# A change to a kernel

A Trainium2 kernel in raw Bass. Each change is traced through the code before it is run; then its result is given, and at the end why.

## The inputs

From the reference program:

~~~python
kernel_name = 'mk_gps_d1_gnn_r32_4b149e'
~~~

The reference program's inputs, by name, type and shape:

~~~text
x: float32 [3125, 256]
src: int32 [53125]
dst: int32 [53125]
edge_type_400: int32 [53125]
L0_gnn_rel1: float32 [400, 256]
L0_gnn_W_in1: float32 [256, 256]
L0_gnn_W_out1: float32 [256, 256]
L0_gnn_W_loop1: float32 [256, 256]
L0_gnn_b1: float32 [256]
L0_gnn_rel2: float32 [400, 256]
L0_gnn_W_in2: float32 [256, 256]
L0_gnn_W_out2: float32 [256, 256]
L0_gnn_W_loop2: float32 [256, 256]
L0_gnn_b2: float32 [256]
L0_gnn_res: float32 [1]
L0_gnn_mu_w: float32 [256, 256]
L0_gnn_mu_b: float32 [256]
L0_mix_Wq: float32 [4, 256, 256]
L0_mix_Wk: float32 [4, 256, 256]
L0_mix_Wv: float32 [4, 256, 256]
L0_mix_Wo: float32 [4, 256, 256]
L0_mix_bo: float32 [4, 256]
L0_mix_ln1_g: float32 [4, 256]
L0_mix_ln1_b: float32 [4, 256]
L0_mix_W1: float32 [4, 256, 1024]
L0_mix_b1: float32 [4, 1024]
L0_mix_W2: float32 [4, 1024, 256]
L0_mix_b2: float32 [4, 256]
L0_mix_ln2_g: float32 [4, 256]
L0_mix_ln2_b: float32 [4, 256]
L0_ffn_sW1: float32 [256, 256]
L0_ffn_sb1: float32 [256]
L0_ffn_sW2: float32 [256, 128]
L0_ffn_sb2: float32 [128]
L0_ffn_sW3: float32 [128, 256]
L0_ffn_sb3: float32 [256]
L0_ffn_eW1: float32 [4, 256, 128]
L0_ffn_eb1: float32 [4, 128]
L0_ffn_eW2: float32 [4, 128, 64]
L0_ffn_eb2: float32 [4, 64]
L0_ffn_eW3: float32 [4, 64, 256]
L0_ffn_eb3: float32 [4, 256]
L0_ffn_gW: float32 [256, 4]
L0_ffn_gb: float32 [4]
~~~

## The kernel

This version passes the check below. Parts that the changes do not touch are left out, as marked.

~~~python
from contextlib import ExitStack
import numpy as np
import concourse.bass as bass
from concourse import mybir
F32 = mybir.dt.float32
I32 = mybir.dt.int32
ALU = mybir.AluOpType
ACT = mybir.ActivationFunctionType
AX = mybir.AxisListType.X
ds = bass.ds
P = 128
D = 256
KC = D // P
T = 125
EP = P
GT = 5
# ... lines 17 to 21 left out
RING = 8
SLOTS = 4
UNIT = 2
WIN = 8
BLOCK = 4
CUT = 112
# ... lines 28 to 32 left out
def build(nc, io, out):
    N = io["x"].shape[0]
    E = io["src"].shape[0]
    L, _, FF = io["L0_mix_W1"].shape
    FC = FF // P
    NT = N // T
    NG = NT // GT
# ... lines 40 to 43 left out
    GL = 2
# ... lines 45 to 49 left out
        for gi in range(NG):
# ... lines 51 to 55 left out
    RU, UW, BU = RING // UNIT, WIN // UNIT, BLOCK // UNIT
    UNITS, WINS = STEPS2 // UNIT, STEPS2 // WIN
    assert all(n % UNIT == 0 for n in STEPS_FRONT + STEPS_JOINT + sum(STEPS_GROUP, ())) and RING == WIN
    SCH = STEPS // 2
# ... lines 60 to 63 left out
    NX = io["L0_ffn_eW1"].shape[0]
    EH2 = io["L0_ffn_eW2"].shape[2]
    SCALE = float(DH) ** -0.25
    AW = D + 1
    PD_INDICES, PD_ROWS, PD_FALLS, PD_KEYS = 3, 10, 25, 46
    EARLY = 15
    PAIR_ROWS = max(r for r in range(1, P + 1) if (E - 1) % r == 0)
# ... lines 71 to 77 stand in the diff
    rel2_d = nc.dram_tensor("second_relation_rows", [STEPS2 // BLOCK, P, BLOCK * D], F32, kind="Internal").ap()
    def group_rows(t, gi):
        return t[ds(gi * (GT * T), GT * T), :].rearrange("(j p) d -> p j d", p=T)
    with ExitStack() as ctx:
        def sb(name, shape, dt=F32):
            return ctx.enter_context(nc.sbuf_tensor(name, shape, dt))
        def sem(name):
            return ctx.enter_context(nc.semaphore(name))
        def bank(name):
            return ctx.enter_context(nc.psum_tensor(name, [P, 512], F32))
        ps_seg = [bank("ps_seg0"), bank("ps_seg1")]
        ps_hid = [bank("ps_hid0"), bank("ps_hid1")]
# ... lines 90 to 94 left out
        ps_two, ps_turn = [ps_dn, ps_kv], [ps_x1, ps_x2]
        xres = sb("xres", [T, NT, D])
        qT_all = sb("qT_all", [P, NT, KC * T])
        accp = sb("acc", [P, 2 * NT, AW])
        acc = accp[0:T]
# ... lines 100 to 107 left out
        bo_b = sb("bo_b", [T, D])
# ... lines 109 to 125 left out
        xh = sb("xh", [T, GT, D])
        hT = sb("hT", [P, GT, KC, T])
        gT = sb("gT", [P, 2, FC, T])
# ... lines 129 to 134 left out
        qrow = sb("qrow", [T, GT, D])
# ... lines 136 to 146 left out
        stat = sb("stat", [T, GT, 6])
        mv = sb("mv", [T, GT, 2])
        var = sb("var", [T, GT])
        seed = sb("seed", [T, GT], I32)
        rstd = sb("rstd", [T, GT])
        tmp = sb("tmp", [T, GT])
# ... lines 153 to 184 left out
        first, tile_of, base, place, bad = (scratch(SCH, 4) for _ in range(5))
# ... lines 186 to 211 left out
        hT_all = qT_all
        gone = last_buf(NT)
        lg, gate, gex = (last_buf(NT, NX) for _ in range(3))
        beat, beat2 = (last_buf(NT, NX, NX) for _ in range(2))
        assert last_at[0] <= 2 * NT * AW
        sb1p, sb2p, eb1p = b1p[:, 0:KC], b1p[:, KC:KC + 1], b1p[:, KC + 1:KC + 1 + NX]
        eb2p = ln2p[0:EH2].rearrange("p m c -> p (m c)")
        gateb = sb("gateb", [T, NX])
        START = {}
        def counted(name, start=0):
            s = sem(name)
            START[id(s)] = start
            return s
# ... lines 225 to 241 left out
        s_r2st = [counted(f"second_relations_stored{h}", 16) for h in range(RING // BLOCK)]
        s_r2ld = [sem(f"second_relations_loaded{b}") for b in range(2 * RING // BLOCK)]
        s_claim = sem("slot_claimed")
        s_msg = counted("messages_ready", RU + 1)
        s_seg = counted("segments_done", RU)
        s_acc = counted("acc_added", 3)
# ... lines 248 to 253 left out
        s_gadd = counted("general_added", 1)
# ... lines 255 to 260 left out
        s_xr = sem("x_ready")
        s_ln = sem("norm_dve")
        s_xha = sem("front_xh_ready")
        s_tra = counted("front_xh_transposed", 2)
        s_hTa = counted("front_hT_ready", 1)
        s_kv = sem("kv_done")
        s_kve = counted("kv_copied", 1)
        s_q = counted("q_done", 2)
        s_qe = counted("q_copied", 1)
# ... lines 270 to 276 left out
        s_ctx = counted("context_done", 1)
        s_cacc = counted("context_added", 1)
# ... lines 279 to 282 left out
        s_qtr = counted("q_transposed", 1)
        s_qTe = counted("qT_copied", 1)
# ... lines 285 to 289 left out
        s_ao = counted("attention_done", 1)
        s_xa = counted("x_attention_added", 1)
        s_xh = sem("xh_ready")
        s_tr = counted("xh_transposed", GT)
        s_hT = counted("hT_ready", 1)
        s_b2 = sem("ffn_bias_added")
        s_up = sem("hidden_done")
        s_gel = counted("gelu_done", 2)
        s_fo = counted("ffn_done", 1)
        s_xf = counted("x_ffn_added", 1)
# ... lines 300 to 302 left out
        s_sc = sem("sums_scaled")
        s_dtr = counted("dense_transposed", SLOTS)
        s_dT = counted("dense_T_ready", 1)
        s_dy = counted("dense_product_done", 2)
        s_db = counted("dense_biased", 2)
        s_dt = sem("dense_tanh")
# ... lines 309 to 328 stand in the diff
        s_e1 = sem("last_hidden1_done")
        s_e1a = counted("last_hidden1_ready", 1)
        s_e2 = sem("last_hidden2_done")
        s_e2a = counted("last_hidden2_ready", 1)
        s_eo = counted("experts_done", 1)
        s_ez = counted("row_combined", 1)
        block = ctx.enter_context(nc.Block())
        class Chain:
            def __init__(self, eng, s, base=0):
                self.eng, self.s, self.base, self.n = eng, s, base, 0
            def __call__(self, ins):
                ins.then_inc(self.s, 1)
                self.n += 1
            def wait(self):
                self.eng.wait_ge(self.s, self.base + self.n)
        def hold(eng, s, value):
            eng.wait_ge(s, value)
            eng.sem_inc(s_claim, 1)
        def inv_sqrt(dve, chain, variance, v, bits, y, t, between=lambda: None):
            chain(dve.tensor_scalar(v, variance, EPS, None, ALU.add))
            chain.wait()
            chain(dve.tensor_scalar(bits, v.bitcast(I32), 1, None, ALU.arith_shift_right))
            chain.wait()
            chain(dve.tensor_scalar(y.bitcast(I32), bits, -1.0, RSQRT_SEED, ALU.mult, ALU.add))
            for newton in range(3):
                if newton == 1:
                    between()
                chain.wait()
                chain(dve.scalar_tensor_tensor(t, y, -0.5, v, ALU.mult, ALU.mult))
                chain.wait()
                chain(dve.tensor_tensor(t, t, y, ALU.mult))
                chain.wait()
                chain(dve.scalar_tensor_tensor(y, t, 1.5, y, ALU.add, ALU.mult))
        def norm_stats(dve, chain, rows, between=lambda: None):
# ... lines 363 to 372 left out
        INV_STEPS = 3 + 9
        NORM_STEPS = 2 * GT + INV_STEPS
# ... lines 375 to 386 left out
        def transpose_rows(pe, dst, rows):
            for c in range(KC):
                ins = pe.transpose(dst[:, c * T:(c + 1) * T], rows[:, c * P:(c + 1) * P], ident[0:T, 0:T])
            return ins
        def pair(j):
            return j // 2 * 2, min(j // 2 * 2 + 2, GT)
        def columns(v):
            return v.rearrange("(c p) -> p c", p=P)
        MOVED = 2 * 16
        def rows_of(w):
            return w.rearrange("(c p) n -> p c n", p=P)
# ... lines 398 to 403 stand in the diff
                for j in range(1, AHEAD + 1):
                    tile(it * AHEAD + j, j, False, False)
            for t in range((NT - 2) // AHEAD * AHEAD + 1, NT):
                tile(t, t, False, t)
# ... lines 408 to 411 left out
        def marks(lay, gi):
            n = STEPS_GROUP[lay][gi] // UNIT
            if lay < L - 1:
# ... lines 415 to 440 left out
        mu_w, sW1, sW2, gW = (last_w(n, KC) for n in ("mu", "sW1", "sW2", "gW"))
# ... lines 442 to 445 left out
        def x_rows(gi):
            return xres[:, ds(gi * GT, GT), :]
        def x_row(t):
            return xres[:, ds(t, 1), :].rearrange("p o d -> p (o d)")
        def over_rows(b):
            return b[:, :].unsqueeze(1).broadcast_to([T, GT, D])
        def e2T_of(e):
            return e2T[:, e // 2, e % 2, :]
        def at_tile(b, t):
            return b[:, ds(t, 1), :].rearrange("p o n -> p (o n)")
# ... lines 456 to 461 left out
        def load_ln1(eng, lay):
            eng.dma_start(ln1p[:, 0, :], columns(io["L0_mix_ln1_g"][lay]),
                         allow_slow_non_contiguous=True).then_inc(s_wqkv, 16)
            eng.dma_start(ln1p[:, 1, :], columns(io["L0_mix_ln1_b"][lay]),
                         allow_slow_non_contiguous=True).then_inc(s_wqkv, 16)
# ... lines 467 to 472 left out
        def load_ln2(eng, lay):
            eng.dma_start(ln2p[:, 0, :], columns(io["L0_mix_ln2_g"][lay]),
                         allow_slow_non_contiguous=True).then_inc(s_ln2, 16)
            eng.dma_start(ln2p[:, 1, :], columns(io["L0_mix_ln2_b"][lay]),
                         allow_slow_non_contiguous=True).then_inc(s_ln2, 16)
        def load_b2(eng, lay):
            eng.dma_start(b2_b[:, :], io["L0_mix_b2"][lay].partition_broadcast(T)).then_inc(s_b2l, 16)
        def load_w1(eng, lay):
            eng.dma_start(w1, rows_of(io["L0_mix_W1"][lay])).then_inc(s_w1, 16)
            eng.dma_start(b1p[:, :], columns(io["L0_mix_b1"][lay]),
                         allow_slow_non_contiguous=True).then_inc(s_w1, 16)
# ... lines 484 to 504 left out
        def _(sp):
# ... lines 506 to 539 left out
            sp.dma_start(res_b[:, :], io["L0_gnn_res"].partition_broadcast(T)).then_inc(s_par, 16)
# ... lines 541 to 543 left out
            with sp.Fori(0, STEPS2 // RING) as it:
                for h in range(RING // BLOCK):
                    for u in range(h * BU, (h + 1) * BU):
                        sp.wait_ge(s_edge[u], it * (2 * 16 * UNIT) + 2 * 16 * UNIT)
                    sp.dma_start(rel2_d[ds(it * (RING // BLOCK) + h, 1)].rearrange("o p (s d) -> p (o s) d", d=D),
                                 rg[:, h * BLOCK:(h + 1) * BLOCK, D:]).then_inc(s_r2st[h], 16)
            sp.wait_ge(s_tr, DENSE_LAYER * NT + (DENSE_GROUP + 2) * GT)
            sp.wait_ge(s_qtr, ((DENSE_LAYER + 1) * NG + DENSE_GROUP - 1) * GT + 1)
# ... lines 552 to 554 left out
            for k in range(SLOTS):
                sp.wait_ge(s_h1[k], MOVED * (len(range(k, NT, SLOTS)) + 1))
            with sp.Fori(0, STEPS2 // (2 * RING)) as it:
                for b in range(len(s_r2ld)):
                    sp.wait_ge(s_msg, it * (2 * RU) + (UNITS + RU + 1 + (b + 1) * BU - 2 * RU))
                    sp.dma_start(rg2[:, b * BLOCK:(b + 1) * BLOCK, :].rearrange("p s d -> p (s d)"),
                                 rel2_d[ds(it * len(s_r2ld) + b, 1)].rearrange("o p n -> p (o n)")).then_inc(s_r2ld[b], 16)
            sp.wait_ge(s_tr, (L * NT + GT))
            dense_rows(1)
            for gi in range(NG):
                sp.wait_ge(s_ez, (gi + 1) * GT + 1)
                move(sp, group_rows(out, gi), x_rows(gi), s_out)
            sp.wait_ge(s_out, MOVED * NG)
        @block.gpsimd
        def _(pool):
# ... lines 570 to 579 left out
            pool.iota(iota_i, [[1, T]], base=0, channel_multiplier=0).then_inc(s_ppool, 1)
            pool.wait_ge(s_ppool, 1)
            pool.affine_select(out=ident[:, :], in_=ident[:, :], compare_op=ALU.not_equal, fill=1.0, base=0,
                               pattern=[[-1, P]], channel_multiplier=1)
            pool.affine_select(out=quad_first, in_=quad_first, compare_op=ALU.not_equal, fill=1.0, base=0,
# ... lines 585 to 589 left out
            pool.wait_ge(s_clr, 1)
            load_table(pool, 0, s_src)
            load_table(pool, 2, s_src)
            pool.memset(zeros[:, :], 0.0)
# ... lines 594 to 599 stand in the diff
                if g == 0:
                    pool.wait_ge(s_xn_st, MOVED * len(range(0, NG, 2)))
                    pool.wait_ge(s_xn_st2, MOVED * len(range(1, NG, 2)))
                    pool.wait_ge(s_rel, 32)
                else:
                    for k in range(SLOTS):
                        pool.wait_ge(s_h1[k], MOVED * (len(range(k, NT, SLOTS)) + 1))
                for step in range(STEPS2):
                    k = step % RING
                    if step % UNIT == 0:
                        pool.wait_ge(s_seg, g * UNITS + step // UNIT + 1)
                    pool.indirect_dma_start(
                        xg[:, k, 0:D], None, rows, bass.IndirectOffsetOnAxis(ap=idx_tab[:, step, 0:1], axis=0))\
                        .then_inc(s_edge[k // UNIT], 16)
                    if g == 0:
                        if k % BLOCK == 0:
                            pool.wait_ge(s_r2st[k // BLOCK], step // RING * 16 + 16)
# ... lines 617 to 622 stand in the diff
                        with pool.Fori(0, GHT) as i:
                            n = i + (g * 2 + half) * GHT
                            hold(pool, s_gadd, n * NT + 1)
                            for t, name in ((gsrc, "src"), (gtype, "edge_type_400"), (gdst, "dst")):
                                pool.dma_start(t, io[name][ds(i * T + half * SPLIT * T, T)].rearrange("(p o) -> p o", o=1),
                                               allow_slow_non_contiguous=True).then_inc(s_gidx, 16)
                            hold(pool, s_gidx, n * 48 + 48)
                            pool.indirect_dma_start(
                                xg[0:T, 0, 0:D], None, rows,
# ... lines 632 to 635 left out
                if g == 0:
                    with pool.Fori(0, NT) as t:
                        pool.wait_ge(s_sc, t + 1)
                        pool.tensor_copy(at_tile(acc, t), zeros[:, :])
# ... lines 640 to 671 stand in the diff
            p.wait()
            for hd in range(P // DH):
                dve.memset(head_mask[hd * DH:(hd + 1) * DH, hd * DH:(hd + 1) * DH], 1.0)
            for e in range(1, NX):
# ... lines 676 to 678 left out
            chain = Chain(dve, s_ln)
            for part_of in (range(EARLY), range(EARLY, NT)):
                for t in part_of:
                    if t % GT == 0:
                        dve.wait_ge(s_x[t // GT], MOVED)
# ... lines 684 to 702 left out
            class Edges:
# ... lines 704 to 710 left out
                def add(self, w):
                    dve.wait_ge(s_seg, self.g * UNITS + (UW * (w + 1) + RU))
                    for m in range(2):
                        dve.wait_ge(s_acc, (self.g * WINS + w) * 2 + (m + 3))
                        a = acc[:, ds(self.rows[m], 1), :].rearrange("p o n -> p (o n)")
                        dve.scalar_tensor_tensor(a, ps_seg[w % 2][0:T, 0:AW],
                                                 in_tile[:, ds(w, 1), m], a, ALU.mult, ALU.add).then_inc(s_acc, 1)
# ... lines 718 to 737 left out
                def stage(self, at):
                    base = (at - self.g * STEPS2) // UNIT
# ... lines 740 to 752 left out
            class Front:
# ... lines 754 to 760 left out
                def row(self, j):
                    return x_row(self.ga * GT + j)
                def stats(self, between):
                    hold(dve, s_xr, self.grp + 1)
                    stats_of("a", self.la, self.ga, self.row, between)
# ... lines 766 to 814 left out
            class Feed:
# ... lines 816 to 818 left out
                def row(self, j):
# ... lines 820 to 823 left out
                def stats(self, between, beside=lambda j: None):
                    def rows(j):
                        beside(j)
                        hold(dve, s_xa, self.tn + (j + 2))
                        return self.row(j)
                    stats_of("b", self.lay, self.gi, rows, between)
# ... lines 830 to 901 left out
            def joint(la, upto, one):
# ... lines 903 to 928 left out
                def beside(j):
                    if j + 1 < GT:
                        b.add_attention(j + 1)
# ... lines 932 to 1003 left out
            def general(g):
                hold(dve, s_acc, (g + 1) * (2 * WINS) + 3)
                with dve.If(dve.value_load(unsorted_i[0:1, 0:1], min_val=0, max_val=1) == 1):
                    for half in range(2):
                        dve.tensor_scalar(gedge, part[:, 0:1], float(half * SPLIT * T), None, ALU.add).then_inc(s_gkey, 1)
                        with dve.Fori(0, GHT) as i:
# ... lines 1010 to 1022 left out
                            with dve.Fori(0, NT) as d:
# ... lines 1024 to 1030 left out
                                dve.tensor_tensor(a, a, ps_seg[0][0:T, 0:AW], ALU.add).then_inc(s_gadd, 1)
                    hold(dve, s_gadd, (g + 1) * (GTILES * NT) + 1)
            def dense(g):
# ... lines 1034 to 1048 left out
                def scale(t, j):
                    dve.wait_ge(s_dtr, t + (g * NT + 1))
# ... lines 1051 to 1053 left out
                    ins.then_inc(s_sc, 1)
                def update(t, j):
                    dve.wait_ge(s_dt, t + (g * NT + 1))
                    v = result(t, j)
                    dve.scalar_tensor_tensor(v, v, res_b[:, 0:1], h_rows[j % AHEAD], ALU.mult, ALU.add).then_inc(s_hn, 1)
                def dense_tile(t, j, first, last):
                    if not last or last + 2 < NT:
                        scale(t + 2, j + 2)
                    dve.wait_ge(s_sc, t + (g * NT + 1))
                    dve.wait_ge(s_dy, t + (g * NT + 3))
                    if g == 0:
                        dve.wait_ge(s_h1[j % SLOTS], (MOVED * (t // SLOTS) if isinstance(t, int) else
                                                      (t - j) * (MOVED // SLOTS) + MOVED * (j // SLOTS)) + MOVED)
                    dve.tensor_tensor(result(t, j), ps_two[j % 2][0:T, 0:D], gb_b[:, :], ALU.add).then_inc(s_db, 1)
                    if not first:
# ... lines 1069 to 1079 stand in the diff
            p(dve.tensor_copy(ramp, ramp_i))
            p(dve.tensor_copy(enum, enum_i))
            dve.wait_ge(s_tabl, 16 * 6)
            p(dve.tensor_copy(step_rows_f[:, 1], step_rows[:, 1]))
# ... lines 1084 to 1090 left out
            p(dve.tensor_copy(first, ps_hid[0][0:SCH, 0:4]))
# ... lines 1092 to 1161 left out
            for lay in range(L):
# ... lines 1163 to 1167 left out
                        general(0)
                        dense(0)
                        dve.memset(v5s[0][:, :, :, P:P + 1], 1.0)
                    iteration(lay, gi, *edges.stage(at_group[lay, gi]))
# ... lines 1172 to 1225 stand in the diff
            dve.wait_ge(s_ege, 1)
            ed(dve.tensor_reduce(gone, lg, AX, ALU.add))
            ed.wait()
            ed(dve.reciprocal(gone, gone))
            ed.wait()
            ed(dve.tensor_tensor(gate, lg, spread(gone), ALU.mult))
# ... lines 1232 to 1234 left out
            dve.tensor_tensor(gex, gate, spread(gone), ALU.subtract).then_inc(s_egx, 1)
            g_own = gate.unsqueeze(3).broadcast_to([T, NT, NX, NX])
            g_oth = gate.unsqueeze(2).broadcast_to([T, NT, NX, NX])
# ... lines 1238 to 1258 left out
            ED0 = ed.base + ed.n
            with dve.Fori(0, NT) as t:
                ed = Chain(dve, s_ed, t * NX + ED0)
                dve.wait_ge(s_eo, t + 2)
                z = z_row(t)
                ed(dve.tensor_tensor(z, z, ps_kv[0:T, 0:D], ALU.add))
                for e in range(NX):
                    ed.wait()
                    o = (ps_kv[0:T, D:2 * D], ps_dn[0:T, 0:D], ps_dn[0:T, D:2 * D], ps_seg[0][0:T, 0:D])[e]
                    ins = dve.scalar_tensor_tensor(z, o, gate[:, ds(t, 1), e], z, ALU.mult, ALU.add)
                    if e < NX - 1:
                        ed(ins)
# ... lines 1271 to 1277 stand in the diff
                load_x(act, gi)
            act.wait_ge(s_const, 1)
            copy(hTa[0:1, 0, 0, 0:1], ones[0:1, 0:1])
            act.wait_ge(s_ln, LN_EARLY)
            for t in range(NT):
# ... lines 1283 to 1286 left out
                if t % GT == GT - 1:
                    ins.then_inc(s_xr, 1)
            class Front:
                k5, qrow = k5s[0], qrows[0]
# ... lines 1291 to 1293 left out
                def norm_out(self, j):
                    act.wait_ge(s_tra, self.tn + (j + 3))
                    act.wait_ge(s_q, self.tn + (j + 1 if j else 2))
# ... lines 1297 to 1299 left out
                    ins.then_inc(s_hTa, 1)
                def kv_out(self, j):
                    if j == 0:
                        act.wait_ge(s_ctx, self.grp + 1)
                    act.wait_ge(s_kv, self.tn + (j + 1))
                    copy(kv5[:, j, :, 0:P], ps_kv[0:T, :].rearrange("p (c d) -> p c d", d=P)).then_inc(s_kve, 1)
                def q_out(self, j):
                    if j == 0:
                        act.wait_ge(s_qtr, self.tn + 1)
                    act.wait_ge(s_q, self.tn + (j + 3))
                    if j < GT - 1:
                        act.wait_ge(s_tra, self.tn + (j + 4))
                    copy(qrow[:, j, :], ps_q[0:T, :]).then_inc(s_qe, 1)
                def k_exp(self):
                    act.wait_ge(s_km, self.grp * KM + (self.la + 8))
                    act.wait_ge(s_cacc, self.grp + 1)
# ... lines 1316 to 1318 left out
                def q_exp(self):
                    act.wait_ge(s_qs, self.grp + 1)
                    act.activation(self.qrow[:, :, :], self.qrow[:, :, :], ACT.Exp, scale=SCALE).then_inc(s_qx, 1)
                def qT_out(self):
                    if self.la:
                        act.wait_ge(s_ao, self.tn + (GT + 1 - NT))
                    for j in range(0, GT, 2):
                        z = pair(j)[1]
                        act.wait_ge(s_qtr, self.tn + (z + 1))
                        copy(qT_all[:, self.ga * GT + j:self.ga * GT + z, :],
                             ps_qT[j][0][:, 0:(z - j) * D].rearrange("p (j n) -> p j n", n=D)[:, :, 0:KC * T])\
                            .then_inc(s_qTe, z - j)
# ... lines 1331 to 1432 left out
            def iteration(lay, gi):
# ... lines 1434 to 1459 left out
                if lay < L - 1 and is_last(gi):
                    act.wait_ge(s_gel, (lay + 1) * (2 * NT) + 2)
                    load_w1(act, lay + 1)
                    act.wait_ge(s_hT, (lay + 1) * NT + 1)
# ... lines 1464 to 1478 left out
                if lay < L - 1 and is_last(gi):
                    act.wait_ge(s_fo, (lay + 1) * NT + 1)
                    load_w2(act, lay + 1)
            def dense(g):
                def dense_tanh(t, j):
                    act.wait_ge(s_db, t + (g * NT + 3))
                    row = h_new[j % SLOTS] if g == 0 else at_tile(acc, t)[:, 0:D]
                    act.activation(row, row, ACT.Tanh).then_inc(s_dt, 1)
                def dense_tile(t, j, first, last):
                    act.wait_ge(s_dtr, t + (g * NT + SLOTS + 1))
                    act.wait_ge(s_dy, t + (g * NT + 1))
                    copy(gT[:, j % 2, 0:4, :].rearrange("p f t -> p (f t)"), ps_hid[0][:, 0:4 * T])
# ... lines 1491 to 1498 stand in the diff
            front_tiles(fronts[0], None, fronts[1])
            act.wait_ge(s_tab, 1)
            for ga in range(1, NG):
                front_tiles(fronts[ga], fronts[ga - 1], None if is_last(ga) else fronts[ga + 1])
            act.wait_ge(s_ctx, NG)
            load_w1(act, 0)
            load_w2(act, 0)
            for lay in range(L):
                joint(lay)
                if lay < L - 1:
                    act.wait_ge(s_wqkv, (lay + 2) * (5 * 16))
                for gi in range(NG):
                    if dense_before(lay, gi):
                        act.wait_ge(s_ctx, (lay + 1) * NG + gi)
                        load_graph(act, 0)
# ... lines 1514 to 1540 stand in the diff
                    act.activation(gT[:, 0, f, :], ps_hid[0][:, f * T:(f + 1) * T], ACT.Relu, bias=sb1p[:, f:f + 1])
                for e in range(NX):
                    ins = act.activation(gT[:, 0, KC + e, :], ps_hid[1][:, e * T:(e + 1) * T], ACT.Relu, bias=eb1p[:, e:e + 1])
                ins.then_inc(s_e1a, 1)
                act.wait_ge(s_e2, t + 1)
                act.wait_ge(s_eo, t + 1)
                act.activation(gT[:, 1, 0, :], ps_x1[:, 0:T], ACT.Relu, bias=sb2p[:, 0:1])
                for e in range(NX):
                    ins = act.activation(e2T_of(e)[0:EH2], ps_x2[0:EH2, e * T:(e + 1) * T], ACT.Relu, bias=eb2p[:, e:e + 1])
# ... lines 1550 to 1556 stand in the diff
                def unit(self):
                    u = self.done
                    self.done += 1
                    if u % UW == 0:
                        pe.wait_ge(s_acc, (self.g * WINS + u // UW) * 2 + 1)
                    pe.wait_ge(s_msg, self.g * UNITS + (u + 2 + RU))
                    for s in range(u * UNIT, (u + 1) * UNIT):
                        ins = pe.matmul(ps_seg[u // UW % 2][0:T, 0:AW], hot[:, s % RING, :], xg[:, s % RING, :],
                                        start=s % WIN == 0, stop=s % WIN == WIN - 1)
                    ins.then_inc(s_seg, 1)
                def stage(self, at):
                    base = (at - self.g * STEPS2) // UNIT
# ... lines 1569 to 1572 left out
            class Front:
# ... lines 1574 to 1577 left out
                def turn(self, j):
                    if j == 0:
                        pe.wait_ge(s_qTe, self.tn + 1)
                    pe.wait_ge(s_hTa, self.tn + (j + 1))
                    pe.wait_ge(s_xha, self.tn + (j + 1))
                    transpose_rows(pe, ps_turn_a, xha[:, j % 2, :]).then_inc(s_tra, 1)
                def qkv(self, j):
                    pe.wait_ge(s_hTa, self.tn + (j + 2))
                    if j == 0:
                        pe.wait_ge(s_cacc, self.grp + 1)
                    pe.wait_ge(s_kve, self.tn + (j + 1))
# ... lines 1589 to 1591 left out
                    pe.wait_ge(s_qe, self.tn + (j + 1))
                    for c in range(KC):
                        ins = pe.matmul(ps_q[0:T, :], hTa[:, j % 2, c, :], wqkv[:, c, 0:D], start=c == 0, stop=c == KC - 1)
                    ins.then_inc(s_q, 1)
                def k_top(self):
                    pe.wait_ge(s_km, self.grp * KM + (self.la + 5))
                    pe.wait_ge(s_kve, self.tn + (GT + 1))
# ... lines 1599 to 1763 left out
            def iteration(lay, gi, upto):
# ... lines 1765 to 1827 left out
                if f:
                    if n:
                        pe.wait_ge(s_hT, n.tn + (GT + 1))
                    for j in range(2, GT):
                        f.turn_q(j)
            def general(g):
                hold(pe, s_acc, (g + 1) * (2 * WINS) + 3)
                with pe.If(pe.value_load(unsorted_i[0:1, 0:1], min_val=0, max_val=1) == 1):
                    with pe.Fori(0, GTILES * NT) as q:
                        pe.wait_ge(s_ghot, q + (g * (GTILES * NT) + 1))
                        pe.matmul(ps_seg[0][0:T, 0:AW], hot[0:T, 0, :], xg[0:T, 0, :], start=True, stop=True).then_inc(s_gseg, 1)
            def dense(g):
                pe.wait_ge(s_gw, (g + 1) * (4 * 16))
                n = (DENSE_LAYER * NG + DENSE_GROUP, L * NG)[g]
                pe.wait_ge(s_xf, n * GT + 1)
                pe.wait_ge(s_gel, n * (2 * GT) + 2)
                pe.wait_ge(s_cacc, (n + NG, L * NG + 1)[g])
                def turn_sums(t, j):
                    k, h = j % SLOTS, j % AHEAD
                    uses = len(range(h, NT, AHEAD))
                    pe.wait_ge(s_dT, t + (g * NT + 1))
                    pe.wait_ge(s_sc, t + (g * NT + 1))
                    pe.wait_ge(s_hx[h], (t - h) * (MOVED // AHEAD) + (g * (uses * MOVED) + MOVED))
                    for m in range(2):
                        transpose_rows(pe, ps_hid[0][:, m * KC * T:(m + 1) * KC * T], staged[k][m])
                    transpose_rows(pe, ps_hid[1], h_rows[h]).then_inc(s_dtr, 1)
                def dense_tile(t, j, first, last):
                    pe.wait_ge(s_dT, t + (g * NT + 2))
                    if not last or last + 1 < NT:
                        turn_sums(t + 1, j + 1)
                    pe.wait_ge(s_db, t + (g * NT + 1))
                    for m in range(3):
                        for c in range(KC):
                            ins = pe.matmul(ps_two[j % 2][0:T, 0:D], gT[:, j % 2, m * KC + c, :], wg[g][:, m, c, :],
# ... lines 1862 to 1869 stand in the diff
                for ch in range(4):
                    ins = pe.transpose(ps_tab[m][0:EP, ch * SCH:(ch + 1) * SCH], step_rows_f[:, m, ch, :], ident[0:SCH, 0:SCH])
                ins.then_inc(s_ppe, 1)
            pe.wait_ge(s_pdve, PD_INDICES)
# ... lines 1874 to 1876 left out
            pe.matmul(ps_hid[0][0:SCH, 0:4], quad_first, step_rows_f[:, 1, :, 0], start=True, stop=True).then_inc(s_ppe, 1)
# ... lines 1878 to 1883 left out
            pe.matmul(ps_hid[1][:, 0:1], ones[0:SCH, :], nspread, start=False, stop=True).then_inc(s_ppe, 1)
# ... lines 1885 to 1905 left out
            for lay in range(L):
                joint(lay, edges.stage(at_joint[lay]))
                if lay < L - 1:
# ... lines 1909 to 1911 left out
                        edges = Edges(1)
                        general(0)
                        dense(0)
                    iteration(lay, gi, edges.stage(at_group[lay, gi]))
# ... lines 1916 to 1959 stand in the diff
                for f in range(KC):
                    for c in range(KC):
                        pe.matmul(ps_hid[0][:, f * T:(f + 1) * T], sW1[:, c, f * P:(f + 1) * P], x[:, c, :],
                                  start=c == 0, stop=c == KC - 1)
                for e in range(NX):
                    for c in range(KC):
                        ins = pe.matmul(ps_hid[1][:, e * T:(e + 1) * T], eW1[:, e, c, :], x[:, c, :],
                                        start=c == 0, stop=c == KC - 1)
                ins.then_inc(s_e1, 1)
            def layer_2(t):
                pe.wait_ge(s_e2a, t + 1)
                pe.wait_ge(s_e1a, t + 2)
# ... lines 1972 to 1976 left out
            def layer_3(t):
                pe.wait_ge(s_e2a, t + 2)
                pe.wait_ge(s_ez, t + 1)
# ... lines 1980 to 1983 left out
                ins.then_inc(s_eo, 1)
# ... lines 1985 to 1992 left out
def kernel(**inputs):
# ... lines 1994 to 1996 left out
    arrays, io = {}, {}
    for name, value in inputs.items():
        a = np.ascontiguousarray(value)
        arrays[name] = a
        io[name] = nc.dram_tensor(name, a.shape, mybir.dt.from_np(a.dtype), kind="ExternalInput").ap()
# ... lines 2002 to 2004 left out
~~~

## The check

Each version is built for the chip and then run in the instruction-level simulator with its race detector on. The run must end, and the outputs must be finite and agree with the reference within bounds. A version can fail by a data race, a semaphore race, a deadlock, NaN or inf, wrong values, a read of memory that it has not written, or a refusal by the build. The simulator fills memory that was never written with NaN and refuses most reads of bytes that still belong to an earlier tile. The race detector takes semaphore waits and drains, with what follows from them, as order. Queue order serves between TensorE's matmuls and transposes, except in the row-tile case below; on another engine it does not order a compute instruction's write after an earlier compute instruction's read, whatever the distance. It also counts as data races, when nothing orders them, two engines on one PSUM bank and 32-partition quadrant, reads included; two matmuls from different row tiles of one tiling mode into one bank and quadrant; and two Pool instructions in which different Q7 cores both read or both write the same 16 partitions, the cores being counted from each operand's start partition. A wait on an engine's compute instruction covers its earlier compute instructions. Most reads of SBUF or PSUM bytes last written under another tensor's name are refused, padding included.

## Change 1, to the kernel above

~~~diff
--- before.py
+++ after.py
@@ -71,7 +71,7 @@
     PAIRS = (E - 1) // PAIR_ROWS
     GTILES = 2 * GHT
     KM = 8
-    LAST_LOADS = 15 + NX
+    LAST_LOADS = 11 + NX
     xn_d = nc.dram_tensor("xn_rows", [N, D], F32, kind="Internal").ap()
     h1_d = nc.dram_tensor("h1_rows", [N, D], F32, kind="Internal").ap()
     rel_d = nc.dram_tensor("relation_rows", [io["L0_gnn_rel1"].shape[0], 2 * D], F32, kind="Internal").ap()
@@ -309,20 +309,20 @@
         s_hn = sem("h_new_ready")
         s_h1 = [counted(f"h1_stored{k}", 32) for k in range(SLOTS)]
         s_azero = sem("acc_zeroed_again")
+        s_emw = sem("mu_weights_loaded")
         s_ew = sem("last_weights_loaded")
-        s_er = sem("x_added")
+        s_er = [sem(f"x_added{gi}") for gi in range(NG)]
         s_zp = sem("mu_bias_added")
         s_ed = sem("last_dve")
-        s_erow = sem("h2_rows_staged")
-        s_etr = counted("h2_transposed", GT)
-        s_eT = counted("h2T_ready", 1)
-        s_emu = counted("mu_done", 1)
-        s_emz = counted("mu_added", 1)
+        s_etr = sem("h2_transposed")
+        s_eT = sem("h2T_ready")
+        s_emu = sem("mu_done")
+        s_emz = sem("mu_added")
         s_exh = sem("last_xh_ready")
-        s_ext = counted("last_xh_transposed", GT)
-        s_exT = counted("last_xhT_ready", 1)
+        s_ext = sem("last_xh_transposed")
+        s_exT = sem("last_xhT_ready")
         s_elg = sem("gate_logits_done")
-        s_elr = counted("gate_logits_read", 1)
+        s_elr = sem("gate_logits_read")
         s_esb = sem("shared_bias_added")
         s_egx = sem("gates_shifted")
         s_ege = sem("gates_exp")
@@ -398,6 +398,16 @@
         def start(eng, *sems):
             for s in sems:
                 eng.sem_inc(s, START.pop(id(s)))
+        H2, MU, ZT = 2, 3, 11
+        LG = ZT + 1
+        DRAIN = LG + 2
+        def is_tile(t):
+            return 0 <= t < NT
+        def dense_and_last(tile, beside):
+            for t in range(NT + DRAIN):
+                if t < NT:
+                    tile(t, t, t == 0, t)
+                beside(t)
         def dense_tiles(eng, tile):
             tile(0, 0, True, False)
             with eng.Fori(0, (NT - 2) // AHEAD) as it:
@@ -594,6 +604,10 @@
             pool.memset(acc[:, :, :], 0.0).then_inc(s_zero, 1)
             for gi in range(1, NG, 2):
                 store_xn(pool, gi, s_xn_st2)
+            def add_x(gi):
+                pool.wait_ge(s_xr, NG * L + gi + 1)
+                for rows in (slice(0, CUT), slice(CUT, T)):
+                    pool.dma_start(x_rows(gi)[rows], group_rows(io["x"], gi)[rows], accum_op=ALU.add).then_inc(s_er[gi], 16)
             pool.wait_ge(s_idx, 1)
             for g in range(GL):
                 rows = (xn_d, h1_d)[g]
@@ -617,6 +631,9 @@
                         pool.indirect_dma_start(
                             rg[:, k, :], None, rel_d, bass.IndirectOffsetOnAxis(ap=idx_tab[:, step, 1:2], axis=0))\
                             .then_inc(s_edge[k // UNIT], 16)
+                if g == GL - 1:
+                    for gi in range(NG - 1):
+                        add_x(gi)
                 hold(pool, s_seg, (g + 1) * UNITS + RU)
                 with pool.If(pool.value_load(unsorted_i[0:1, 0:1], min_val=0, max_val=1) == 1):
                     for half in range(2):
@@ -640,32 +657,35 @@
                         pool.tensor_copy(at_tile(acc, t + NT), zeros[:, :]).then_inc(s_azero, 1)
             pool.wait_ge(s_xr, NG * (L + 1))
             for t, src in (
-                (mu_w, rows_of(io["L0_gnn_mu_w"])), (sW1, rows_of(io["L0_ffn_sW1"])), (sW2, rows_of(io["L0_ffn_sW2"])),
+                (bo_b[:, :], io["L0_gnn_mu_b"].partition_broadcast(T)), (mu_w, rows_of(io["L0_gnn_mu_w"])),
+                (gW, rows_of(io["L0_ffn_gW"])), (gateb[:, :], io["L0_ffn_gb"].partition_broadcast(T)),
+            ):
+                pool.dma_start(t, src, allow_slow_non_contiguous=True).then_inc(s_emw, 16)
+            add_x(NG - 1)
+            pool.wait_ge(s_emw, 16 * 4)
+            for gi in range(NG):
+                pool.wait_ge(s_er[gi], MOVED)
+                pool.tensor_tensor(x_rows(gi), x_rows(gi), over_rows(bo_b), ALU.add).then_inc(s_zp, 1)
+            for t, src in (
+                (sW1, rows_of(io["L0_ffn_sW1"])), (sW2, rows_of(io["L0_ffn_sW2"])),
                 (sW3, io["L0_ffn_sW3"]), (eW2, io["L0_ffn_eW2"].rearrange("e p n -> p e n")),
                 (eW3[0:EH2], io["L0_ffn_eW3"].rearrange("e p n -> p e n")),
                 (eW3[EH2:EH2 + 1], io["L0_ffn_eb3"].rearrange("(o e) n -> o e n", o=1)),
-                (gW, rows_of(io["L0_ffn_gW"])), (sb1p, columns(io["L0_ffn_sb1"])),
+                (sb1p, columns(io["L0_ffn_sb1"])),
                 (sb2p, columns(io["L0_ffn_sb2"])), (eb1p, io["L0_ffn_eb1"].rearrange("e p -> p e")),
                 (eb2p, io["L0_ffn_eb2"].rearrange("e p -> p e")),
-                (bo_b[:, :], io["L0_gnn_mu_b"].partition_broadcast(T)),
                 (b2_b[:, :], io["L0_ffn_sb3"].partition_broadcast(T)),
-                (gateb[:, :], io["L0_ffn_gb"].partition_broadcast(T)),
             ):
                 pool.dma_start(t, src, allow_slow_non_contiguous=True).then_inc(s_ew, 16)
             for e in range(NX):
                 pool.dma_start(eW1[:, e], rows_of(io["L0_ffn_eW1"][e])).then_inc(s_ew, 16)
-            for gi in range(NG):
-                pool.dma_start(x_rows(gi), group_rows(io["x"], gi), accum_op=ALU.add).then_inc(s_er, 16)
-            pool.wait_ge(s_er, 16 * NG)
             pool.wait_ge(s_ew, 16 * LAST_LOADS)
-            for gi in range(NG):
-                pool.tensor_tensor(x_rows(gi), x_rows(gi), over_rows(bo_b), ALU.add).then_inc(s_zp, 1)
             for gi in range(NG):
                 pool.wait_ge(s_exh, (gi + 1) * GT)
                 pool.tensor_tensor(x_rows(gi), x_rows(gi), over_rows(b2_b), ALU.add).then_inc(s_esb, 1)
         @block.vector
         def _(dve):
-            start(dve, s_gadd, s_msg, s_acc, s_xa, s_xf, s_db, s_emz, s_ez, s_elr, s_cacc)
+            start(dve, s_gadd, s_msg, s_acc, s_xa, s_xf, s_db, s_ez, s_cacc)
             p = Chain(dve, s_pdve)
             dve.memset(lmask[:, :, :], 0.0)
             p(dve.memset(head_mask[:, :], 0.0))
@@ -1069,11 +1089,55 @@
                         update(t - 1, j - 1)
                 scale(0, 0)
                 scale(1, 1)
-                dense_tiles(dve, dense_tile)
-                update(NT - 1, NT - 1)
-                hold(dve, s_hn, (g + 1) * NT)
                 if g == 0:
+                    dense_tiles(dve, dense_tile)
+                    update(NT - 1, NT - 1)
+                    hold(dve, s_hn, NT)
                     dve.wait_ge(s_azero, NT)
+                else:
+                    dense_and_last(dense_tile, lambda t: z_beside(t, update))
+            def z_row(t):
+                return x_row(t)
+            def logits(gi):
+                dve.wait_ge(s_elg, gi + 1)
+                dve.tensor_tensor(lg[:, gi * GT:(gi + 1) * GT, :], ps_seg[1][0:T, 0:GT * NX].rearrange("p (j e) -> p j e", e=NX),
+                                  gateb[:, :].unsqueeze(1).broadcast_to([T, GT, NX]), ALU.add).then_inc(s_elr, 1)
+            def z_beside(s, update):
+                if s == 0:
+                    dve.wait_ge(s_emw, 16 * 4)
+                if s == NT:
+                    update(NT - 1, NT - 1)
+                if s == GT:
+                    dve.wait_ge(s_sc, GL * NT - NT + GT + 2)
+                    dve.memset(acc[EH2:EH2 + 1, NT:NT + 2, 0:2 * T], 1.0).then_inc(s_ed, 1)
+                if s >= LG + GT and (s - LG) % GT == 0:
+                    logits((s - LG) // GT - 1)
+                t = s - MU - 1
+                gi, j = t // GT, t % GT
+                ed = Chain(dve, s_ed, gi * NORM_STEPS + 1 + j)
+                if is_tile(t):
+                    z = z_row(t)
+                    if j == 0:
+                        dve.wait_ge(s_zp, gi + 1)
+                    dve.wait_ge(s_emu, t + 1)
+                    dve.tensor_tensor(z, z, ps_seg[0][0:T, 0:D], ALU.add).then_inc(s_emz, 1)
+                    dve.wait_ge(s_emz, t + 1)
+                    ed(dve.bn_stats(stat[:, j, :], z))
+                    if j == GT - 1:
+                        ed.wait()
+                        dve.wait_ge(s_exh, gi * GT)
+                        for k in range(GT):
+                            ed(dve.bn_aggr(mv[:, k, :], stat[:, k, :]))
+                        ed.wait()
+                        inv_sqrt(dve, ed, mv[:, :, 1], var[:, :], seed[:, :], rstd[:, :], tmp[:, :])
+                        ed.wait()
+                for k in range(2):
+                    g1 = s - MU - 1 - GT - k
+                    if g1 >= 0 and g1 % GT == 0 and is_tile(g1):
+                        for i in (range(3), range(3, GT))[k]:
+                            row = at_tile(acc, g1 + i)[:, 0:D]
+                            dve.tensor_scalar(row, z_row(g1 + i), mv[:, i, 0:1], rstd[:, i:i + 1], ALU.subtract,
+                                              ALU.mult).then_inc(s_exh, 1)
             fronts = [Alone(0, ga) for ga in range(NG)]
             dve.wait_ge(s_const, 1)
             p(dve.tensor_copy(part[:, :], part_i))
@@ -1172,54 +1236,10 @@
             edges.flush()
             general(1)
             dense(1)
-            dve.wait_ge(s_ew, 16 * LAST_LOADS)
-            dve.memset(acc[EH2:EH2 + 1, NT:NT + 2, 0:2 * T], 1.0).then_inc(s_ed, 1)
-            def z_row(t):
-                return x_row(t)
-            def stage_h2(gi):
-                dve.wait_ge(s_etr, gi * GT + GT)
-                dve.tensor_copy(qrow[:, :, :], acc[:, ds(gi * GT, GT), 0:D]).then_inc(s_erow, 1)
-            def group_z(gi, last):
-                ed = Chain(dve, s_ed, gi * NORM_STEPS + 1)
-                def stats(j):
-                    hold(dve, s_emz, gi * GT + (j + 2))
-                    ed(dve.bn_stats(stat[:, j, :], z_row(gi * GT + j)))
-                dve.wait_ge(s_zp, gi + 1)
-                for j in range(GT):
-                    dve.wait_ge(s_emu, gi * GT + (j + 2))
-                    z = z_row(gi * GT + j)
-                    dve.tensor_tensor(z, z, ps_two[j % 2][0:T, 0:D], ALU.add).then_inc(s_emz, 1)
-                    if j:
-                        stats(j - 1)
-                if not last:
-                    stage_h2(gi + 1)
-                stats(GT - 1)
-                hold(dve, ed.s, ed.base + ed.n)
-                for j in range(GT):
-                    ed(dve.bn_aggr(mv[:, j, :], stat[:, j, :]))
-                ed.wait()
-                inv_sqrt(dve, ed, mv[:, :, 1], var[:, :], seed[:, :], rstd[:, :], tmp[:, :])
-                hold(dve, ed.s, ed.base + ed.n)
-                for j in range(GT):
-                    dve.wait_ge(s_ext, gi * GT + (j + 1))
-                    dve.tensor_scalar(xh[:, j, :], z_row(gi * GT + j), mv[:, j, 0:1], rstd[:, j:j + 1], ALU.subtract,
-                                      ALU.mult).then_inc(s_exh, 1)
-            def logits(gi):
-                dve.wait_ge(s_elg, gi + 1)
-                dve.tensor_tensor(lg[:, ds(gi * GT, GT), :], ps_seg[1][0:T, 0:GT * NX].rearrange("p (j e) -> p j e", e=NX),
-                                  gateb[:, :].unsqueeze(1).broadcast_to([T, GT, NX]), ALU.add).then_inc(s_elr, 1)
-            stage_h2(0)
-            group_z(0, False)
-            with dve.Fori(0, NG - 2) as it:
-                group_z(it + 1, False)
-                logits(it)
-            group_z(NG - 1, True)
-            logits(NG - 2)
-            logits(NG - 1)
             ed = Chain(dve, s_ed, NG * NORM_STEPS + 1)
             def spread(v):
                 return v.unsqueeze(2).broadcast_to([T, NT, NX])
-            dve.wait_ge(s_elr, NG + 1)
+            dve.wait_ge(s_elr, NG)
             ed(dve.tensor_reduce(gone, lg, AX, ALU.max))
             ed.wait()
             dve.tensor_tensor(lg, lg, spread(gone), ALU.subtract).then_inc(s_egx, 1)
@@ -1271,7 +1291,7 @@
                 ins.then_inc(s_ez, 1)
         @block.scalar
         def _(act):
-            start(act, s_hTa, s_kve, s_qe, s_qTe, s_hT, s_gel, s_dT, s_eT, s_exT, s_e1a, s_e2a)
+            start(act, s_hTa, s_kve, s_qe, s_qTe, s_hT, s_gel, s_dT, s_e1a, s_e2a)
             def copy(dst, src):
                 return act.activation(dst, src, ACT.Identity)
             for gi in range(1, NG, 2):
@@ -1491,8 +1511,24 @@
                     copy(gT[:, j % 2, 4:6, :].rearrange("p f t -> p (f t)"), ps_hid[1][:, 0:2 * T]).then_inc(s_dT, 1)
                     if not first:
                         dense_tanh(t - 1, j - 1)
-                dense_tiles(act, dense_tile)
-                dense_tanh(NT - 1, NT - 1)
+                if g == 0:
+                    dense_tiles(act, dense_tile)
+                    dense_tanh(NT - 1, NT - 1)
+                else:
+                    dense_and_last(dense_tile, lambda t: turned_beside(t, dense_tanh))
+            def turned_beside(s, dense_tanh):
+                if s == NT:
+                    dense_tanh(NT - 1, NT - 1)
+                t = s - 1 - H2
+                if is_tile(t):
+                    act.wait_ge(s_etr, t + 1)
+                    if t >= GT:
+                        act.wait_ge(s_emu, t - GT + 1)
+                    copy(hT[:, t % GT, :, :].rearrange("p c t -> p (c t)"), ps_turn[t % 2][:, 0:KC * T]).then_inc(s_eT, 1)
+                t = s - 1 - ZT
+                if is_tile(t):
+                    act.wait_ge(s_ext, t + 1)
+                    copy(hT_all[:, t, :], ps_turn[t % 2][:, 0:KC * T]).then_inc(s_exT, 1)
             act.wait_ge(s_wqkv, 5 * 16)
             fronts = [Alone(0, ga) for ga in range(NG)]
             fronts[0].norm_out(0)
@@ -1514,27 +1550,12 @@
                         dense(0)
                     iteration(lay, gi)
             dense(1)
-            act.wait_ge(s_ew, 16 * LAST_LOADS)
-            act.wait_ge(s_ed, 1)
-            def h2_T(gi):
-                for j in range(GT):
-                    act.wait_ge(s_etr, gi * GT + (GT + j + 1))
-                    copy(hT[:, j, :, :].rearrange("p c t -> p (c t)"), ps_turn[j % 2][:, 0:KC * T]).then_inc(s_eT, 1)
-            def z_T(gi):
-                for j in range(GT):
-                    act.wait_ge(s_ext, gi * GT + (GT + j + 1))
-                    copy(gT[:, j % 2, 0:KC, :].rearrange("p c t -> p (c t)"), ps_hid[j % 2][:, 0:KC * T])
-                    copy(hT_all[:, ds(gi * GT + j, 1), :].rearrange("p o n -> p (o n)"), ps_hid[j % 2][:, 0:KC * T])\
-                        .then_inc(s_exT, 1)
-            h2_T(0)
-            with act.Fori(0, NG - 1) as gi:
-                h2_T(gi + 1)
-                z_T(gi)
-            z_T(NG - 1)
             for m in range(2):
                 act.wait_ge(s_egx, m + 1)
                 gates = (lg, gex)[m]
                 act.activation(gates, gates, ACT.Exp).then_inc(s_ege, 1)
+            act.wait_ge(s_ew, 16 * LAST_LOADS)
+            act.wait_ge(s_ed, 1)
             with act.Fori(0, NT) as t:
                 act.wait_ge(s_e1, t + 1)
                 for f in range(KC):
@@ -1550,7 +1571,7 @@
                 ins.then_inc(s_e2a, 1)
         @block.tensor
         def _(pe):
-            start(pe, s_seg, s_tra, s_q, s_tr, s_ao, s_fo, s_dy, s_dtr, s_emu, s_ctx, s_qtr, s_etr, s_ext, s_eo, *s_h1, *s_r2st)
+            start(pe, s_seg, s_tra, s_q, s_tr, s_ao, s_fo, s_dy, s_dtr, s_ctx, s_qtr, s_eo, *s_h1, *s_r2st)
             class Edges:
                 def __init__(self, g):
                     self.g, self.done = g, 0
@@ -1862,8 +1883,43 @@
                                             start=m == 0 and c == 0, stop=m == 2 and c == KC - 1)
                     ins.then_inc(s_dy, 1)
                 turn_sums(0, 0)
-                dense_tiles(pe, dense_tile)
-                pe.wait_ge(s_db, (g + 1) * NT + 2)
+                if g == 0:
+                    dense_tiles(pe, dense_tile)
+                    pe.wait_ge(s_db, NT + 2)
+                else:
+                    dense_and_last(dense_tile, mu_beside)
+                    pe.wait_ge(s_db, GL * NT + 2)
+            def mu_beside(s):
+                t = s - H2
+                if is_tile(t):
+                    pe.wait_ge(s_hn, NT + t + 1)
+                    if t > ZT - H2:
+                        pe.wait_ge(s_exT, t - (ZT - H2))
+                    transpose_rows(pe, ps_turn[t % 2], at_tile(acc, t)[:, 0:D]).then_inc(s_etr, 1)
+                t = s - MU
+                if is_tile(t):
+                    if t == 0:
+                        pe.wait_ge(s_emw, 16 * 4)
+                    pe.wait_ge(s_eT, t + 1)
+                    pe.wait_ge(s_emz, t)
+                    for c in range(KC):
+                        ins = pe.matmul(ps_seg[0][0:T, 0:D], hT[:, t % GT, c, :], mu_w[:, c, :], start=c == 0, stop=c == KC - 1)
+                    ins.then_inc(s_emu, 1)
+                t = s - ZT
+                if is_tile(t):
+                    pe.wait_ge(s_exh, t + 1)
+                    transpose_rows(pe, ps_turn[t % 2], at_tile(acc, t)[:, 0:D]).then_inc(s_ext, 1)
+                t = s - LG
+                if is_tile(t):
+                    j = t % GT
+                    pe.wait_ge(s_exT, t + 1)
+                    if j == 0:
+                        pe.wait_ge(s_elr, t // GT)
+                    for c in range(KC):
+                        ins = pe.matmul(ps_seg[1][0:T, j * NX:(j + 1) * NX], hT_all[:, t, c * T:(c + 1) * T], gW[:, c, :],
+                                        start=c == 0, stop=c == KC - 1)
+                    if j == GT - 1:
+                        ins.then_inc(s_elg, 1)
             fronts = [Alone(0, ga) for ga in range(NG)]
             pe.wait_ge(s_const, 1)
             def turn_table(m):
@@ -1916,44 +1972,7 @@
             general(1)
             dense(1)
             pe.wait_ge(s_ew, 16 * LAST_LOADS)
-            pe.wait_ge(s_hn, GL * NT)
-            def mu_group(gi):
-                dn = gi * GT
-                def turn_h2(j):
-                    pe.wait_ge(s_eT, dn + (j if j else 1))
-                    pe.wait_ge(s_erow, gi + 1)
-                    transpose_rows(pe, ps_turn[j % 2], qrow[:, j, :]).then_inc(s_etr, 1)
-                turn_h2(0)
-                for j in range(GT):
-                    if j + 1 < GT:
-                        turn_h2(j + 1)
-                    pe.wait_ge(s_eT, dn + (j + 2))
-                    pe.wait_ge(s_emz, dn + (j if j else 1))
-                    for c in range(KC):
-                        ins = pe.matmul(ps_two[j % 2][0:T, 0:D], hT[:, j, c, :], mu_w[:, c, :], start=c == 0, stop=c == KC - 1)
-                    ins.then_inc(s_emu, 1)
-            def logit_group(gi):
-                dn = gi * GT
-                def turn_z(j):
-                    pe.wait_ge(s_exT, dn + (j if j else 1))
-                    pe.wait_ge(s_exh, dn + (j + 1))
-                    transpose_rows(pe, ps_hid[j % 2], xh[:, j, :]).then_inc(s_ext, 1)
-                turn_z(0)
-                for j in range(GT):
-                    if j + 1 < GT:
-                        turn_z(j + 1)
-                    if j == 0:
-                        pe.wait_ge(s_elr, gi + 1)
-                    pe.wait_ge(s_exT, dn + (j + 2))
-                    for c in range(KC):
-                        ins = pe.matmul(ps_seg[1][0:T, j * NX:(j + 1) * NX], gT[:, j % 2, c, :], gW[:, c, :], start=c == 0,
-                                        stop=c == KC - 1)
-                ins.then_inc(s_elg, 1)
-            mu_group(0)
-            with pe.Fori(0, NG - 1) as gi:
-                mu_group(gi + 1)
-                logit_group(gi)
-            logit_group(NG - 1)
+            pe.wait_ge(s_emz, NT)
             def layer_1(t):
                 x = hT_all[:, ds(t, 1), :].rearrange("p o (c t) -> p (o c) t", c=KC)
                 pe.wait_ge(s_e1a, t + 1)
~~~

### Trace

1. Hunks in order.
- `LAST_LOADS` goes from 15+NX to 11+NX.
- Semaphores: new `s_emw`; `s_er` becomes one per group; `s_etr, s_eT, s_emu, s_emz, s_ext, s_exT, s_elr` lose their start counts; `s_erow` goes.
- New helper `dense_and_last` with offsets H2=2, MU=3, ZT=11, LG=12, DRAIN=14.
- Pool: `add_x` is issued early, split in two DMAs; four loads go on `s_emw`, the rest on `s_ew`.
- DVE: `z_beside` replaces `stage_h2`/`group_z`; buffers `acc`, `xres`, `stat`, `mv`, `rstd`, `lg`; banks `ps_seg[0]`, `ps_seg[1]`.
- ACT: `turned_beside` copies `ps_turn` to `hT` and `hT_all`.
- PE: `mu_beside` uses `ps_turn`, `ps_seg[0]`, `ps_seg[1]`; the final wait is now `s_emz`.

2. Load counts. The second tuple holds sW1, sW2, sW3, eW2, two eW3 pieces, sb1p, sb2p, eb1p, eb2p, b2_b: 11, plus NX for `eW1`. This matches `LAST_LOADS`. The first tuple holds four, matching `16 * 4`. `add_x` issues two DMAs of 16, matching `MOVED` = 32. Each wait takes the full total of its semaphore, as the Trainium skill's DMA page asks.

3. Start counts. `counted` entries must be popped by `start`. The seven changed semaphores are plain `sem` now and are gone from the three `start` lists. The waits lose their offset: `s_elr, NG` instead of NG+1. Closed.

4. Is `add_x(gi)` early enough to race with x? ACT increments `s_xr` NG times at the front; the old wait for everything was `NG * (L + 1)`, so group gi of the last layer is count NG*L+gi+1, as written, if the hidden increments go in group order. After the last layer the next printed user of those rows is Pool's add, which waits `s_er[gi]`, then DVE through `s_zp`. The row slices 0:112 and 112:125 are disjoint, so no two accumulates meet.

5. Can Pool block here for ever? `add_x` for gi < NG-1 stands after all gathers of the g=1 step loop are issued. The last iterations on PE, ACT and DVE need the gathers but, in the printed lines, nothing later from Pool. The last group is added only after general(1). DVE waits `s_emw` at s=0, after its own general(1). No cycle.

6. PE at a middle step s=14. `dense_tile(14)` needs `s_dT` for tile 14 and `s_db` for tile 12. h2 tile 12 needs `s_hn` NT+13, that is update(12), which DVE does at its step 13. mu of tile 11 needs `s_eT` 12 (ACT step 14) and `s_emz` 11 (tile 10, added at DVE step 14). DVE step 14 needs `s_dy` of tile 14, issued earlier in PE step 14, and `s_emu` 11 from PE step 13. ACT step 14 needs `s_etr` 12 from PE step 13, `s_emu` 7, and `s_ext` 3 for z tile 2 from PE step 13. Every wait points at an earlier step, or earlier in the same one. No deadlock.

7. `ps_turn` sharing. At step s, h2 tile s-2 uses bank s%2 and z tile s-11 uses bank (s-1)%2. For h2 at s=12 (t=10, bank 0), the last user is z tile 0 from s=11; `t > ZT - H2` gives wait `s_exT` ≥ 1, its copy. For z at s=11 (bank 0), the last user is h2 tile 8 from s=10; the mu of tile 8 at s=11 already waited `s_eT` ≥ 9. In the drain, z at s=NT+3 follows z at NT+1 in that bank; the logits at NT+2 waited `s_exT` NT-9, which is tile NT-10, exactly that one. PE never writes a bank under ACT's read.

8. `ps_seg`. mu t waits `s_emz` ≥ t, so tile t-1 is read out. The first mu is after `s_hn`, a DVE instruction later than all DVE edge adds. Logits of group 1 begin at s=17 and wait `s_elr` ≥ 1; DVE calls `logits(0)` at s=17 on `s_elg` ≥ 1, signalled at PE s=16. DVE's logits stand before the z add and need only PE step 16. The last, group NG-1, falls at s=NT+12, inside NT+14 steps. The logit matmuls finish each `j` before the next start flag, so clearing bits harms no open group.

9. `hT` and `hT_all`. ACT overwrites `hT[t%5]` after `s_emu` ≥ t-4, so mu t-5 is done. Earlier PE readers of `hT` and of `qT_all` precede the transposes that ACT waits for. Whether staging rows of dense share `hT` stands in omitted lines.

10. In-place z-hat in `acc`. DVE writes row t at s=gi*5+9 or +10. The h2 read of row t by PE is covered by `s_emu` ≥ t+1, taken before that row's z add. PE's z transpose waits `s_exh` ≥ t+1, and rows are issued in tile order 0,1,2 then 3,4. PE reads tile 0 at s=11, after s=9.

11. DVE's own order. `bn_stats` waits `s_emz`. Group 0: increments come from `bn_stats` at s=4, the memset at s=5, four more stats to s=8: six in all; the wait at j=4 is base 1+4 plus 1 = 6. Then 5 aggregates and 12 steps give 22 = `NORM_STEPS` per group. The next `bn_aggr` waits `s_exh` ≥ gi*5, so `mv` and `rstd` are read out; `stat` is reused at s=9 after `ed.wait()`.

12. The memset is now the second increment of `s_ed`. Does ACT's `wait_ge(s_ed, 1)` still cover it? On its own it does not; but ACT has waited `s_egx`, incremented by a DVE instruction after the memset, and a wait covers earlier instructions. All `s_ed` increments are from DVE, in order, so the count is not ambiguous. The memset's target, acc tiles NT and NT+1, is read by scale(0) and scale(1); `s_sc` ≥ NT+7 precedes it, and at s=5 eight scales are issued. No hang.

13. `lg` is cut from the `acc` store at an omitted offset. In the old code `logits(0)` already ran before the last groups' h2 rows were staged. In the new code it runs at s=17, when scale has issued through tile min(19, NT-1) and PE has transposed z for tiles 0..4. An overlap would need a tile still live then; the printed lines show none.

14. Tail. `update(NT-1)` on DVE at s=NT needs `dense_tanh(NT-1)` at ACT s=NT, which needs `s_db` from DVE step NT-1. PE takes h2 tile NT-1 at s=NT+1. Layer 1 reads `hT_all` after the final `s_exT`; `ps_seg[0]` is clear by `s_emz` NT; `ps_two` by `s_db` GL*NT+2. The later `b2_b` add waits `s_exh`, which covers the z reads.

15. Operands. z add and logits each read one PSUM tensor; Pool touches SBUF only; accumulate DMAs are issued from Pool, as the Trainium skill's DMA page requires.

16. No fault was found. The riskiest new access is the shared `ps_turn` bank between h2 and z transposes, closed by `pe.wait_ge(s_exT, t - (ZT - H2))` and the mu wait on `s_eT`. The remaining doubt is aliasing in omitted lines (`hT`, `lg`). The forecast is a pass.

Verdict before the run: it passes the check (chance of passing: 77 in 100).

### Result

The version passed the check.

## Why change 1 passed

A near version deadlocked:

~~~text
DeadlockException: Deadlock detected!
simulate(): machine quiescent with 19 timeline(s) still parked — deadlock:
  core 0 I-13873: parked on SemWait { wait: SyncWait { sync_type: semaphore, id: 199, ant_name: Some("dense_product_done"), wait_mode: sem_ge_imm, wait_value: Some(39), wait_reg: None }, receive_overhead_ns: 7 }
  core 0 I-17100: parked on SemWait { wait: SyncWait { sync_type: semaphore, id: 217, ant_name: Some("h2_transposed"), wait_mode: sem_ge_imm, wait_value: Some(9), wait_reg: None }, receive_overhead_ns: 4 }
[cut]
~~~

From that version to this one:

~~~diff
--- before.py
+++ after.py
@@ -1894,6 +1894,6 @@
                 if is_tile(t):
                     pe.wait_ge(s_hn, NT + t + 1)
-                    if t >= ZT - H2 - 1:
-                        pe.wait_ge(s_exT, t - (ZT - H2 - 2))
+                    if t > ZT - H2:
+                        pe.wait_ge(s_exT, t - (ZT - H2))
                     transpose_rows(pe, ps_turn[t % 2], at_tile(acc, t)[:, 0:D]).then_inc(s_etr, 1)
                 t = s - MU
~~~

The tightest place is `ps_turn`, shared by two pipelines on one PE queue. At step s, PE transposes h2 tile s-2 into `ps_turn[t % 2]`, then z tile s-11 later in the same step. An h2 tile t must not overwrite z tile t-10 before ACT copies it. `if t > ZT - H2: pe.wait_ge(s_exT, t - (ZT - H2))` first acts at t=10, step 12, and asks for 1. That is z tile 0, which PE transposed at step 11 and ACT copies at its step 12, so the producer precedes the wait. For every later t, count t-9 means z tile t-10: same bank, one PE step earlier.

The near version waited from t=8 for `t - 7`. At step 10 PE asked for `s_exT` 1, while z tile 0's transpose stood behind that wait, at step 11. The rule, from the code: an in-order queue cannot pass a wait whose producer depends on its own later instruction.

The message fits. "h2_transposed" parked at 9 is ACT's `pe`-fed wait `act.wait_ge(s_etr, t + 1)` for t=8. "dense_product_done" at 39 is likely DVE's `t + (g * NT + 3)` for tile 11, if NT is 25. The printed part does not show PE's own parked wait.

On a chip. No chip run of this version is shown, and a pass in the simulator leaves that open.

The trace in hindsight. The forecast was right. Step 7 decided it: it identifies the bank at t=10, z tile 0 from s=11 and `s_exT` ≥ 1, and step 16 names that line as the riskiest. Step 6's middle trip at s=14 leaves out the `s_exT` ≥ 3 wait of h2 tile 12; it is met by z tile 2, transposed at PE step 13, so its conclusion stands.

Step 13 is one tile short in "PE has transposed z for tiles 0..4": `s_elg` 1 comes at PE step 16, after z tile 5's transpose, so it is 0..5.

Step 12's "read by scale(0) and scale(1)" and step 13's `lg` placement rested on left-out lines, as did step 9's `hT` doubt. The pass shows no fault from these, in the simulator only.

To carry over. When two software-pipelined stages on one in-order engine share a bank, check at the first guarded trip that the instruction feeding the awaited count's producer is issued on that engine at an earlier step, or earlier in the same one, and that it is the bank's previous user.
